# Field-interaction kernel: two-slot x split buffer, deeper W staging rings, and a rescheduled first tile

A Trainium2 kernel in raw Bass, reviewed for correctness before it was run.

## The reference

~~~python
import numpy as np
import jax
import jax.numpy as jnp
def _softmax(x, axis=-1):
    return jax.nn.softmax(x, axis=axis)
def _gelu(x):
    return jax.nn.gelu(x, approximate=True)
def _silu(x):
    return jax.nn.silu(x)
def _sigmoid(x):
    return jax.nn.sigmoid(x)
def _layernorm(x, axis=-1, eps=1e-5):
    m = jnp.mean(x, axis=axis, keepdims=True)
    v = jnp.var(x, axis=axis, keepdims=True)
    return (x - m) / jnp.sqrt(v + eps)
def _scatter_add(tgt, idx, src, axis=0):
    return tgt.at[idx].add(src)
def _segment_sum(src, seg, n):
    return jax.ops.segment_sum(src, seg, n)
kernel_name = 'mk_rec_standalone_d1_rec_57976f'
def setup_inputs(seed: int = 0):
    np.random.seed(seed)
    _w = jnp.asarray
    def _rec_inputs():
        import jax
        import jax.numpy as jnp
        _rk = jax.random.key(seed)
        r_x = 7.22013e-05 + 1.00017 * jax.random.normal(jax.random.fold_in(_rk, 1), (4096, 32, 64), jnp.float32)
        return r_x
    r_x = _rec_inputs()
    def _L0_rec_setup():
        import jax, jax.numpy as jnp
        import numpy as np
        from itertools import combinations
        NUM_FIELDS = 32
        DIM = 64
        BATCH = 4096
        _PAIRS = np.array(list(combinations(range(NUM_FIELDS), 2)), dtype=np.int32)
        IDX_I = jnp.asarray(_PAIRS[:, 0])
        IDX_J = jnp.asarray(_PAIRS[:, 1])
        key = jax.random.key(seed)
        k1, k2 = jax.random.split(key)
        P = _PAIRS.shape[0]
        x = jax.random.normal(k1, (BATCH, NUM_FIELDS, DIM), dtype=jnp.float32)
        W = jax.random.normal(k2, (P, DIM, DIM), dtype=jnp.float32) * (1.0 / np.sqrt(DIM))
        return {'x': x, 'W': W}
    _L0_rec_all = _L0_rec_setup()
    _L0_rec_in = {k: v for k, v in _L0_rec_all.items() if k in ('W', )}
    del _L0_rec_all
    return {
        "r_x": r_x,
        "L0_rec_W": _L0_rec_in["W"],
    }
def reference(r_x, L0_rec_W):
    import jax
    import jax.numpy as jnp
    def _L0_rec_ref(x, W):
        import jax, jax.numpy as jnp
        import numpy as np
        from itertools import combinations
        NUM_FIELDS = 32
        DIM = 64
        BATCH = 4096
        _PAIRS = np.array(list(combinations(range(NUM_FIELDS), 2)), dtype=np.int32)
        IDX_I = jnp.asarray(_PAIRS[:, 0])
        IDX_J = jnp.asarray(_PAIRS[:, 1])
        xi = x[:, IDX_I, :]
        xj = x[:, IDX_J, :]
        out = jnp.einsum('bpd,ped->bpe', xi, W) * xj
        return out
    y = _L0_rec_ref(r_x, L0_rec_W)
    return y
_drawn_inputs = setup_inputs
def setup_inputs(seed=0):
    import zlib
    import numpy as np
    out = dict(_drawn_inputs(seed))
    spreads = {}
    factors = {}
    for name, (base, spread) in spreads.items():
        noise = np.random.default_rng([zlib.crc32(name.encode()), seed]).standard_normal(out[name].shape)
        drawn = base * np.exp(spread * noise) if base else spread * noise
        out[name] = jnp.asarray(drawn.astype(out[name].dtype))
    for name, factor in factors.items():
        out[name] = (out[name] * factor).astype(out[name].dtype)
    return out
~~~

## The kernel before

This version passed the check below.

~~~python
from contextlib import ExitStack
import concourse.bass as bass
from concourse import mybir
def field_interaction_kernel(nc: bass.Bass, x_dram: bass.AP, w_dram: bass.AP, out_dram: bass.AP):
    fp32 = mybir.dt.float32
    fp32r = mybir.dt.float32r
    ALU = mybir.AluOpType
    P = 128
    BATCH, FIELDS, DIM = x_dram.shape
    PAIRS = w_dram.shape[0]
    TILES = BATCH // P
    SENDERS = FIELDS - 1
    assert PAIRS == FIELDS * (FIELDS - 1) // 2 and 2 * DIM == P and BATCH % (2 * P) == 0
    BANK = 512
    BANK_PAIRS = BANK // DIM
    CHUNK_PAIRS = 2 * BANK_PAIRS
    GROUPS = 16
    GROUP_PAIRS = PAIRS // GROUPS
    GROUP_COLS = GROUP_PAIRS * DIM
    CHUNKS = 2 * GROUPS
    assert PAIRS == GROUPS * GROUP_PAIRS and CHUNK_PAIRS < GROUP_PAIRS <= 2 * CHUNK_PAIRS
    PSUM_SLOTS = 3
    STORE_SLOTS = 4
    assert GROUPS % STORE_SLOTS == 0
    FILL_FIELDS = BANK // P
    FILLS = -(-SENDERS // FILL_FIELDS)
    FILL_SLOTS = 4
    FILL_BANKS = 2
    AHEAD = 2
    assert FILLS % FILL_SLOTS == 0 and AHEAD <= FILL_BANKS
    PIECES = 4
    PIECE_FILLS = FILLS // PIECES
    PIECE_FIELDS = PIECE_FILLS * FILL_FIELDS
    assert PIECE_FILLS == AHEAD
    W_RUN = 8
    W_ROWS = P * W_RUN
    W_HALF = W_RUN // 2
    W_BLOCKS = PAIRS * DIM // W_ROWS
    W_SLOTS = 3
    W_AHEAD = 2
    assert W_BLOCKS * W_ROWS == PAIRS * DIM and W_HALF * P == BANK and W_ROWS == CHUNK_PAIRS * DIM
    FIRST_STORE_SLOTS = STORE_SLOTS - 1
    FIRST_PSUM_SLOTS = PSUM_SLOTS - 1
    W_PSUM = PSUM_SLOTS - 1
    first_pair = [i * (2 * FIELDS - i - 1) // 2 for i in range(FIELDS)]
    def chunk_pairs(c):
        start = c // 2 * GROUP_PAIRS + c % 2 * CHUNK_PAIRS
        return start, min(start + CHUNK_PAIRS, (c // 2 + 1) * GROUP_PAIRS)
    def runs(start, end):
        found = []
        for i in range(SENDERS):
            a, b = max(start, first_pair[i]), min(end, first_pair[i + 1])
            if a < b:
                found.append((i, a, b - a))
        return found
    def fields_of(fill):
        return range(fill * FILL_FIELDS, min((fill + 1) * FILL_FIELDS, SENDERS))
    def chunk_of(pair):
        return next(c for c in range(CHUNKS) if pair < chunk_pairs(c)[1])
    first_chunk = [chunk_of(first_pair[fields_of(n)[0]]) for n in range(FILLS)]
    last_chunk = [chunk_of(first_pair[fields_of(n)[-1] + 1] - 1) for n in range(FILLS)]
    def piece(p):
        return slice(p * PIECE_FIELDS, min((p + 1) * PIECE_FIELDS, SENDERS))
    def store_slot(t, g):
        if isinstance(t, int) and t == 0:
            return FIRST_STORE_SLOTS if g == GROUPS - 1 else g % FIRST_STORE_SLOTS
        return g % STORE_SLOTS
    def stores_before(t, g):
        slot = store_slot(t, g)
        if isinstance(t, int) and t == 0:
            return sum(store_slot(0, f) == slot for f in range(g))
        in_first = sum(store_slot(0, f) == slot for f in range(GROUPS))
        return (t - 1) * (GROUPS // STORE_SLOTS) + (in_first + g // STORE_SLOTS)
    splits_in_step = {0: [(0, 1)], 1: [(0, 2)], 2: [(0, 3)], 4: [(1, 0)]}
    for p in range(1, PIECES):
        splits_in_step.setdefault(first_chunk[PIECE_FILLS * (p + 1) - 1 - AHEAD] + 1, []).append((1, p))
    x_view = x_dram.rearrange("b f d -> b (f d)")
    out_view = out_dram.rearrange("b p e -> b (p e)")
    w_view = w_dram.rearrange("p e d -> (p e) d").rearrange("(q r) d -> q (r d)", r=W_RUN)
    ctx = ExitStack()
    with ctx:
        def sbuf(name, shape, dtype=fp32):
            return ctx.enter_context(nc.sbuf_tensor(name, shape, dtype))
        def sem(name):
            return ctx.enter_context(nc.semaphore(name))
        w_t = sbuf("w_t", [P, PAIRS * DIM], fp32r)
        x_rows = sbuf("x_rows", [P, 2, FIELDS, DIM])
        x_split = sbuf("x_split", [P, SENDERS, 2, DIM])
        STRAIGHT, CROSSED = 0, 1
        x_t = sbuf("x_t", [P, FILL_SLOTS, 2, FILL_FIELDS * P], fp32r)
        identity = sbuf("identity", [P, P])
        w_raw_cols = W_SLOTS * W_RUN * DIM
        w_split_cols = W_SLOTS * W_HALF * 2 * DIM
        w_at = (STORE_SLOTS - 1) * GROUP_COLS
        store_ring = sbuf("store_ring", [P, max(STORE_SLOTS * GROUP_COLS, w_at + w_raw_cols + w_split_cols)])
        w_raw = store_ring[:, w_at:w_at + w_raw_cols].rearrange("p (s r d) -> p s r d", s=W_SLOTS, r=W_RUN)
        w_split = store_ring[:, w_at + w_raw_cols:w_at + w_raw_cols + w_split_cols] \
            .rearrange("p (s r h d) -> p s r h d", s=W_SLOTS, r=W_HALF, h=2)
        products = ctx.enter_context(nc.psum_tensor("products", [P, PSUM_SLOTS, 2 * BANK], fp32))
        transposes = ctx.enter_context(nc.psum_tensor("transposes", [P, FILL_BANKS, BANK], fp32))
        identity_zeroed = sem("identity_zeroed")
        identity_ready = sem("identity_ready")
        w_loaded = [sem(f"w_loaded{s}") for s in range(W_SLOTS)]
        w_hi_ready = sem("w_hi_ready")
        w_lo_ready = sem("w_lo_ready")
        w_transposed = sem("w_transposed")
        w_even_out = sem("w_even_out")
        w_odd_out = sem("w_odd_out")
        x_loaded = [sem(f"x_loaded{s}") for s in range(2)]
        x_hi_ready = sem("x_hi_ready")
        x_lo_ready = sem("x_lo_ready")
        fill_transposed = sem("fill_transposed")
        fill_ready = sem("fill_ready")
        chunk_ready = sem("chunk_ready")
        chunk_done = sem("chunk_done")
        stored = [sem(f"stored{s}") for s in range(STORE_SLOTS)]
        block = ctx.enter_context(nc.Block())
        def w_t_half(h):
            b, odd = divmod(h, 2)
            cols = w_t[:, b * W_ROWS:(b + 1) * W_ROWS].rearrange("p (q r) -> p q r", r=W_RUN)
            return cols[:, :, odd * W_HALF:(odd + 1) * W_HALF]
        def w_bank(h):
            return products[:, W_PSUM, h % 2 * BANK:(h % 2 + 1) * BANK]
        def w_raw_half(h):
            b, odd = divmod(h, 2)
            return w_raw[:, b % W_SLOTS, odd * W_HALF:(odd + 1) * W_HALF, :]
        @block.sync
        def _(sp):
            def load_w(b):
                if b >= W_SLOTS:
                    sp.wait_ge(w_lo_ready, 2 * (b - W_SLOTS + 1))
                sp.dma_start(w_raw[:, b % W_SLOTS, :, :].rearrange("p r d -> p (r d)"),
                             w_view[b * P:(b + 1) * P, :]).then_inc(w_loaded[b % W_SLOTS], 16)
            def load_x(t, s):
                sp.dma_start(x_rows[:, s, :, :].rearrange("p f d -> p (f d)"),
                             x_view[bass.ds(t * P, P), :]).then_inc(x_loaded[s], 16)
            def store(t, g):
                slot = store_slot(t, g)
                sp.wait_ge(chunk_done, t * CHUNKS + 2 * (g + 1))
                sp.dma_start(out_view[bass.ds(t * P, P), g * GROUP_COLS:(g + 1) * GROUP_COLS],
                             store_ring[:, slot * GROUP_COLS:(slot + 1) * GROUP_COLS]).then_inc(stored[slot], 16)
            LOADS_AHEAD = W_AHEAD + W_SLOTS
            load_w(0)
            load_x(0, 0)
            for b in range(1, LOADS_AHEAD):
                load_w(b)
            for c in range(CHUNKS):
                if c + LOADS_AHEAD < W_BLOCKS:
                    load_w(c + LOADS_AHEAD)
                if c == 1:
                    load_x(1, 1)
                if c % 2:
                    store(0, c // 2)
            load_x(2, 0)
            with sp.Fori(0, TILES // 2 - 2) as k:
                for s in (1, 0):
                    for g in range(GROUPS):
                        store(2 * k + 2 - s, g)
                    load_x(2 * k + 4 - s, s)
            for t in range(TILES - 3, TILES):
                for g in range(GROUPS):
                    store(t, g)
                if t == TILES - 3:
                    load_x(TILES - 1, 1)
            for slot in range(STORE_SLOTS):
                last_group = GROUPS - STORE_SLOTS + slot
                sp.wait_ge(stored[slot], 16 * (stores_before(TILES - 1, last_group) + 1))
        @block.gpsimd
        def _(pool):
            nc.gpsimd.memset(identity[:, :], 0.0).then_inc(identity_zeroed, 1)
            pool.wait_ge(identity_zeroed, 1)
            nc.gpsimd.affine_select(out=identity[:, :], in_=identity[:, :], compare_op=ALU.not_equal, fill=1.0,
                                    base=0, pattern=[[-1, P]], channel_multiplier=1).then_inc(identity_ready, 1)
            def w_lo(b):
                for h in (2 * b, 2 * b + 1):
                    pool.wait_ge(w_hi_ready, h + 1)
                    split = w_split[:, h % W_SLOTS, :, :, :]
                    nc.gpsimd.tensor_tensor(split[:, :, 1, :], w_raw_half(h), split[:, :, 0, :],
                                            ALU.subtract).then_inc(w_lo_ready, 1)
            def x_lo(t, s, p):
                pool.wait_ge(x_hi_ready, t * PIECES + p + 1)
                nc.gpsimd.tensor_tensor(x_split[:, piece(p), 1, :], x_rows[:, s, piece(p), :],
                                        x_split[:, piece(p), 0, :], ALU.subtract).then_inc(x_lo_ready, 1)
            w_lo(0)
            x_lo(0, 0, 0)
            for b in range(1, W_AHEAD + 1):
                w_lo(b)
            for c in range(CHUNKS):
                if c + W_AHEAD + 1 < W_BLOCKS:
                    w_lo(c + W_AHEAD + 1)
                for t, p in splits_in_step.get(c, []):
                    x_lo(t, t, p)
            with pool.Fori(0, TILES // 2 - 1) as k:
                for s in range(2):
                    for p in range(PIECES):
                        x_lo(2 * k + 2 + s, s, p)
        @block.scalar
        def _(act):
            def w_hi(b):
                act.wait_ge(w_loaded[b % W_SLOTS], 16 * (b // W_SLOTS + 1))
                for h in (2 * b, 2 * b + 1):
                    if h >= W_SLOTS:
                        act.wait_ge(w_transposed, h - W_SLOTS + 1)
                    nc.scalar.copy(w_split[:, h % W_SLOTS, :, 0, :].bitcast(fp32r),
                                   w_raw_half(h)).then_inc(w_hi_ready, 1)
            def w_out(b):
                h = 2 * b + 1
                act.wait_ge(w_transposed, h + 1)
                nc.scalar.copy(w_t_half(h), w_bank(h).rearrange("p (r q) -> p q r", q=P)).then_inc(w_odd_out, 1)
            def x_hi(s, p):
                nc.scalar.copy(x_split[:, piece(p), 0, :].bitcast(fp32r),
                               x_rows[:, s, piece(p), :]).then_inc(x_hi_ready, 1)
            def fill_out(t, n):
                slot, cols = n % FILL_SLOTS, len(fields_of(n)) * P
                act.wait_ge(fill_transposed, t * FILLS + n + 1)
                if not (isinstance(t, int) and t == 0 and n < FILL_SLOTS):
                    used = last_chunk[(n - FILL_SLOTS) % FILLS] + 1
                    act.wait_ge(chunk_ready, t * CHUNKS + used - (CHUNKS if n < FILL_SLOTS else 0))
                for way, start, lanes in ((STRAIGHT, 0, P), (CROSSED, 0, DIM), (CROSSED, DIM, DIM)):
                    source = DIM - start if way == CROSSED else start
                    last = nc.scalar.copy(x_t[start:start + lanes, slot, way, 0:cols],
                                          transposes[source:source + lanes, n % FILL_BANKS, 0:cols])
                last.then_inc(fill_ready, 1)
            def tile(t, k, s, last_tile):
                for n in range(FILLS):
                    fill_out(t, n)
                    if (n + 1) % PIECE_FILLS == 0 and not last_tile:
                        if n + 1 == PIECE_FILLS:
                            act.wait_ge(x_loaded[1 - s], 16 * (k + 1 + s))
                        x_hi(1 - s, n // PIECE_FILLS)
            w_hi(0)
            act.wait_ge(x_loaded[0], 16)
            x_hi(0, 0)
            for b in range(1, W_AHEAD):
                w_hi(b)
            for n in range(AHEAD):
                fill_out(0, n)
            w_out(0)
            w_hi(W_AHEAD)
            for b in range(1, W_AHEAD):
                w_out(b)
            for c in range(CHUNKS):
                if c + W_AHEAD + 1 < W_BLOCKS:
                    w_hi(c + W_AHEAD + 1)
                if c + W_AHEAD < W_BLOCKS:
                    w_out(c + W_AHEAD)
                for t, p in splits_in_step.get(c, []):
                    if (t, p) == (1, 0):
                        act.wait_ge(x_loaded[1], 16)
                    x_hi(t, p)
                for n in range(FILLS - AHEAD):
                    if first_chunk[n] == c:
                        fill_out(0, n + AHEAD)
            with act.Fori(0, TILES // 2 - 1) as k:
                tile(2 * k + 1, k, 1, False)
                tile(2 * k + 2, k + 1, 0, False)
            tile(TILES - 1, TILES // 2 - 1, 1, True)
        @block.vector
        def _(dve):
            def w_out(b):
                h = 2 * b
                dve.wait_ge(w_transposed, h + 1)
                nc.vector.tensor_copy(w_t_half(h), w_bank(h).rearrange("p (r q) -> p q r", q=P)).then_inc(w_even_out, 1)
            def chunk(t, s, c):
                first_tile = isinstance(t, int) and t == 0
                group = c // 2
                start, end = chunk_pairs(c)
                if c % 2 == 0 and not (first_tile and stores_before(t, group) == 0):
                    dve.wait_ge(stored[store_slot(t, group)], 16 * stores_before(t, group))
                dve.wait_ge(chunk_ready, t * CHUNKS + c + 1)
                slot = c % (FIRST_PSUM_SLOTS if first_tile else PSUM_SLOTS)
                for i, pair, count in runs(start, end):
                    j = i + 1 + pair - first_pair[i]
                    at = store_slot(t, group) * GROUP_COLS + (pair - group * GROUP_PAIRS) * DIM
                    last = nc.vector.tensor_tensor(
                        store_ring[:, at:at + count * DIM],
                        products[:, slot, (pair - start) * DIM:(pair - start + count) * DIM],
                        x_rows[:, s, j:j + count, :].rearrange("p f d -> p (f d)"), ALU.mult)
                last.then_inc(chunk_done, 1)
            for b in range(W_AHEAD):
                w_out(b)
            for c in range(CHUNKS):
                if c + W_AHEAD < W_BLOCKS:
                    w_out(c + W_AHEAD)
                chunk(0, 0, c)
            with dve.Fori(0, TILES // 2 - 1) as k:
                for s in (1, 0):
                    for c in range(CHUNKS):
                        chunk(2 * k + 2 - s, s, c)
            for c in range(CHUNKS):
                chunk(TILES - 1, 1, c)
        @block.tensor
        def _(pe):
            def w_transpose(b):
                for h in (2 * b, 2 * b + 1):
                    pe.wait_ge(w_lo_ready, h + 1)
                    if b >= 1:
                        pe.wait_ge(w_odd_out if h % 2 else w_even_out, b)
                    for r in range(W_HALF):
                        last = nc.tensor.transpose(w_bank(h)[:, r * P:(r + 1) * P],
                                                   w_split[:, h % W_SLOTS, r, :, :].rearrange("p h d -> p (h d)"),
                                                   identity[:, :])
                    last.then_inc(w_transposed, 1)
            def transpose_fill(t, n):
                if n % PIECE_FILLS == 0:
                    pe.wait_ge(x_lo_ready, t * PIECES + n // PIECE_FILLS + 1)
                for f, i in enumerate(fields_of(n)):
                    last = nc.tensor.transpose(transposes[:, n % FILL_BANKS, f * P:(f + 1) * P],
                                               x_split[:, i, :, :].rearrange("p h d -> p (h d)"), identity[:, :])
                last.then_inc(fill_transposed, 1)
            def chunk(t, c, last_tile):
                first_tile = isinstance(t, int) and t == 0
                start, end = chunk_pairs(c)
                slots = FIRST_PSUM_SLOTS if first_tile else PSUM_SLOTS
                slot = c % slots
                if c >= slots:
                    pe.wait_ge(chunk_done, t * CHUNKS + c - slots + 1)
                elif not first_tile and c < 2:
                    pe.wait_ge(chunk_done, t * CHUNKS - (1 - c))
                if first_tile and c < W_BLOCKS:
                    pe.wait_ge(w_even_out, c + 1)
                    pe.wait_ge(w_odd_out, c + 1)
                for bank in range(start, end, BANK_PAIRS):
                    for i, pair, count in runs(bank, min(bank + BANK_PAIRS, end)):
                        n, f = divmod(i, FILL_FIELDS)
                        if pair == first_pair[i] and f == 0:
                            pe.wait_ge(fill_ready, t * FILLS + n + 1)
                            if n + AHEAD < FILLS:
                                transpose_fill(t, n + AHEAD)
                            elif not last_tile:
                                transpose_fill(t + 1, n + AHEAD - FILLS)
                        at = (pair - start) * DIM
                        for way in (CROSSED, STRAIGHT):
                            last = nc.tensor.matmul(products[:, slot, at:at + count * DIM],
                                                    x_t[:, n % FILL_SLOTS, way, f * P:(f + 1) * P],
                                                    w_t[:, pair * DIM:(pair + count) * DIM],
                                                    start=way == CROSSED, stop=way == STRAIGHT)
                last.then_inc(chunk_ready, 1)
            pe.wait_ge(identity_ready, 1)
            for n in range(AHEAD):
                transpose_fill(0, n)
            for b in range(W_AHEAD):
                w_transpose(b)
            for c in range(CHUNKS):
                if c + W_AHEAD < W_BLOCKS:
                    w_transpose(c + W_AHEAD)
                chunk(0, c, False)
            with pe.Fori(1, TILES - 1) as t:
                for c in range(CHUNKS):
                    chunk(t, c, False)
            for c in range(CHUNKS):
                chunk(TILES - 1, c, True)
_INS = ["r_x", "L0_rec_W"]
def kernel(**inputs):
    import numpy as _np
    import concourse.bacc as _bacc
    from concourse import mybir as _mybir
    from concourse.bass_utils import run_bass_kernel_spmd as _run
    nc = _bacc.Bacc("TRN2", target_bir_lowering=False, num_devices=1)
    arrays, args = {}, []
    for name in _INS:
        a = _np.ascontiguousarray(inputs[name])
        arrays[f"in_{name}"] = a
        args.append(nc.dram_tensor(f"in_{name}", a.shape, _mybir.dt.from_np(a.dtype), kind="ExternalInput").ap())
    batch, _, dim = inputs["r_x"].shape
    pairs = inputs["L0_rec_W"].shape[0]
    args.append(nc.dram_tensor("out_dram", (batch, pairs, dim), _mybir.dt.from_np(_np.dtype("float32")),
                               kind="ExternalOutput").ap())
    field_interaction_kernel(nc, *args)
    r = _run(nc, [arrays], core_ids=[0])
    return r.results[0]["out_dram"]
~~~

## The change

The change shrinks the hi/lo split of x from all 31 sending fields to a ring of two eight-field pieces. ScalarE refills a piece once its fills have left PSUM. The freed SBUF deepens the W pipeline of the first tile to five raw-load slots and four split slots. The first tile's x transposes move to fixed chunk steps (`fill_step`), and W block 0 goes first, so that W and x work interleave evenly and the load of x tile 1 can come later.

~~~diff
--- before.py
+++ after.py
@@ -28,16 +28,18 @@
     FILL_BANKS = 2
     AHEAD = 2
     assert FILLS % FILL_SLOTS == 0 and AHEAD <= FILL_BANKS
     PIECES = 4
+    PIECE_SLOTS = 2
     PIECE_FILLS = FILLS // PIECES
     PIECE_FIELDS = PIECE_FILLS * FILL_FIELDS
     assert PIECE_FILLS == AHEAD
     W_RUN = 8
     W_ROWS = P * W_RUN
     W_HALF = W_RUN // 2
     W_BLOCKS = PAIRS * DIM // W_ROWS
-    W_SLOTS = 3
+    W_SLOTS = 5
+    W_SPLITS = 4
     W_AHEAD = 2
     assert W_BLOCKS * W_ROWS == PAIRS * DIM and W_HALF * P == BANK and W_ROWS == CHUNK_PAIRS * DIM
     FIRST_STORE_SLOTS = STORE_SLOTS - 1
     FIRST_PSUM_SLOTS = PSUM_SLOTS - 1
@@ -70,11 +72,14 @@
         if isinstance(t, int) and t == 0:
             return sum(store_slot(0, f) == slot for f in range(g))
         in_first = sum(store_slot(0, f) == slot for f in range(GROUPS))
         return (t - 1) * (GROUPS // STORE_SLOTS) + (in_first + g // STORE_SLOTS)
-    splits_in_step = {0: [(0, 1)], 1: [(0, 2)], 2: [(0, 3)], 4: [(1, 0)]}
-    for p in range(1, PIECES):
-        splits_in_step.setdefault(first_chunk[PIECE_FILLS * (p + 1) - 1 - AHEAD] + 1, []).append((1, p))
+    fill_step = {n: max(first_chunk[n - AHEAD] if n >= AHEAD else 0, 2 * n - 1) for n in range(1, FILLS)}
+    splits_in_step = {0: (0, 1)}
+    for n in range(PIECES):
+        done = fill_step[PIECE_FILLS * (n + 1) - 1]
+        splits_in_step[done + 1] = divmod(n + PIECE_SLOTS, PIECES)
+    assert len(splits_in_step) == PIECES + 1 and max(splits_in_step) < CHUNKS
     x_view = x_dram.rearrange("b f d -> b (f d)")
     out_view = out_dram.rearrange("b p e -> b (p e)")
     w_view = w_dram.rearrange("p e d -> (p e) d").rearrange("(q r) d -> q (r d)", r=W_RUN)
     ctx = ExitStack()
@@ -84,19 +89,19 @@
         def sem(name):
             return ctx.enter_context(nc.semaphore(name))
         w_t = sbuf("w_t", [P, PAIRS * DIM], fp32r)
         x_rows = sbuf("x_rows", [P, 2, FIELDS, DIM])
-        x_split = sbuf("x_split", [P, SENDERS, 2, DIM])
+        x_split = sbuf("x_split", [P, PIECE_SLOTS, PIECE_FIELDS, 2, DIM])
         STRAIGHT, CROSSED = 0, 1
         x_t = sbuf("x_t", [P, FILL_SLOTS, 2, FILL_FIELDS * P], fp32r)
         identity = sbuf("identity", [P, P])
         w_raw_cols = W_SLOTS * W_RUN * DIM
-        w_split_cols = W_SLOTS * W_HALF * 2 * DIM
+        w_split_cols = W_SPLITS * W_HALF * 2 * DIM
         w_at = (STORE_SLOTS - 1) * GROUP_COLS
         store_ring = sbuf("store_ring", [P, max(STORE_SLOTS * GROUP_COLS, w_at + w_raw_cols + w_split_cols)])
         w_raw = store_ring[:, w_at:w_at + w_raw_cols].rearrange("p (s r d) -> p s r d", s=W_SLOTS, r=W_RUN)
         w_split = store_ring[:, w_at + w_raw_cols:w_at + w_raw_cols + w_split_cols] \
-            .rearrange("p (s r h d) -> p s r h d", s=W_SLOTS, r=W_HALF, h=2)
+            .rearrange("p (s r h d) -> p s r h d", s=W_SPLITS, r=W_HALF, h=2)
         products = ctx.enter_context(nc.psum_tensor("products", [P, PSUM_SLOTS, 2 * BANK], fp32))
         transposes = ctx.enter_context(nc.psum_tensor("transposes", [P, FILL_BANKS, BANK], fp32))
         identity_zeroed = sem("identity_zeroed")
         identity_ready = sem("identity_ready")
@@ -114,8 +119,10 @@
         chunk_ready = sem("chunk_ready")
         chunk_done = sem("chunk_done")
         stored = [sem(f"stored{s}") for s in range(STORE_SLOTS)]
         block = ctx.enter_context(nc.Block())
+        def x_split_piece(p, half):
+            return x_split[:, p % PIECE_SLOTS, 0:piece(p).stop - piece(p).start, half, :]
         def w_t_half(h):
             b, odd = divmod(h, 2)
             cols = w_t[:, b * W_ROWS:(b + 1) * W_ROWS].rearrange("p (q r) -> p q r", r=W_RUN)
             return cols[:, :, odd * W_HALF:(odd + 1) * W_HALF]
@@ -146,9 +153,9 @@
                 load_w(b)
             for c in range(CHUNKS):
                 if c + LOADS_AHEAD < W_BLOCKS:
                     load_w(c + LOADS_AHEAD)
-                if c == 1:
+                if c == CHUNKS // 2:
                     load_x(1, 1)
                 if c % 2:
                     store(0, c // 2)
             load_x(2, 0)
@@ -173,24 +180,27 @@
                                     base=0, pattern=[[-1, P]], channel_multiplier=1).then_inc(identity_ready, 1)
             def w_lo(b):
                 for h in (2 * b, 2 * b + 1):
                     pool.wait_ge(w_hi_ready, h + 1)
-                    split = w_split[:, h % W_SLOTS, :, :, :]
+                    split = w_split[:, h % W_SPLITS, :, :, :]
                     nc.gpsimd.tensor_tensor(split[:, :, 1, :], w_raw_half(h), split[:, :, 0, :],
                                             ALU.subtract).then_inc(w_lo_ready, 1)
             def x_lo(t, s, p):
                 pool.wait_ge(x_hi_ready, t * PIECES + p + 1)
-                nc.gpsimd.tensor_tensor(x_split[:, piece(p), 1, :], x_rows[:, s, piece(p), :],
-                                        x_split[:, piece(p), 0, :], ALU.subtract).then_inc(x_lo_ready, 1)
+                nc.gpsimd.tensor_tensor(x_split_piece(p, 1), x_rows[:, s, piece(p), :],
+                                        x_split_piece(p, 0), ALU.subtract).then_inc(x_lo_ready, 1)
             w_lo(0)
             x_lo(0, 0, 0)
             for b in range(1, W_AHEAD + 1):
                 w_lo(b)
             for c in range(CHUNKS):
                 if c + W_AHEAD + 1 < W_BLOCKS:
                     w_lo(c + W_AHEAD + 1)
-                for t, p in splits_in_step.get(c, []):
+                if c in splits_in_step:
+                    t, p = splits_in_step[c]
                     x_lo(t, t, p)
+            for p in range(PIECE_SLOTS, PIECES):
+                x_lo(1, 1, p)
             with pool.Fori(0, TILES // 2 - 1) as k:
                 for s in range(2):
                     for p in range(PIECES):
                         x_lo(2 * k + 2 + s, s, p)
@@ -198,18 +208,18 @@
         def _(act):
             def w_hi(b):
                 act.wait_ge(w_loaded[b % W_SLOTS], 16 * (b // W_SLOTS + 1))
                 for h in (2 * b, 2 * b + 1):
-                    if h >= W_SLOTS:
-                        act.wait_ge(w_transposed, h - W_SLOTS + 1)
-                    nc.scalar.copy(w_split[:, h % W_SLOTS, :, 0, :].bitcast(fp32r),
+                    if h >= W_SPLITS:
+                        act.wait_ge(w_transposed, h - W_SPLITS + 1)
+                    nc.scalar.copy(w_split[:, h % W_SPLITS, :, 0, :].bitcast(fp32r),
                                    w_raw_half(h)).then_inc(w_hi_ready, 1)
             def w_out(b):
                 h = 2 * b + 1
                 act.wait_ge(w_transposed, h + 1)
                 nc.scalar.copy(w_t_half(h), w_bank(h).rearrange("p (r q) -> p q r", q=P)).then_inc(w_odd_out, 1)
             def x_hi(s, p):
-                nc.scalar.copy(x_split[:, piece(p), 0, :].bitcast(fp32r),
+                nc.scalar.copy(x_split_piece(p, 0).bitcast(fp32r),
                                x_rows[:, s, piece(p), :]).then_inc(x_hi_ready, 1)
             def fill_out(t, n):
                 slot, cols = n % FILL_SLOTS, len(fields_of(n)) * P
                 act.wait_ge(fill_transposed, t * FILLS + n + 1)
@@ -223,35 +233,37 @@
                 last.then_inc(fill_ready, 1)
             def tile(t, k, s, last_tile):
                 for n in range(FILLS):
                     fill_out(t, n)
-                    if (n + 1) % PIECE_FILLS == 0 and not last_tile:
-                        if n + 1 == PIECE_FILLS:
+                    if (n + 1) % PIECE_FILLS == 0:
+                        later, p = divmod(n // PIECE_FILLS + PIECE_SLOTS, PIECES)
+                        if later and p == 0 and not last_tile:
                             act.wait_ge(x_loaded[1 - s], 16 * (k + 1 + s))
-                        x_hi(1 - s, n // PIECE_FILLS)
+                        if not later or not last_tile:
+                            x_hi((s + later) % 2, p)
             w_hi(0)
             act.wait_ge(x_loaded[0], 16)
             x_hi(0, 0)
+            w_out(0)
             for b in range(1, W_AHEAD):
                 w_hi(b)
-            for n in range(AHEAD):
-                fill_out(0, n)
-            w_out(0)
+            fill_out(0, 0)
             w_hi(W_AHEAD)
             for b in range(1, W_AHEAD):
                 w_out(b)
             for c in range(CHUNKS):
                 if c + W_AHEAD + 1 < W_BLOCKS:
                     w_hi(c + W_AHEAD + 1)
                 if c + W_AHEAD < W_BLOCKS:
                     w_out(c + W_AHEAD)
-                for t, p in splits_in_step.get(c, []):
+                if c in splits_in_step:
+                    t, p = splits_in_step[c]
                     if (t, p) == (1, 0):
                         act.wait_ge(x_loaded[1], 16)
                     x_hi(t, p)
-                for n in range(FILLS - AHEAD):
-                    if first_chunk[n] == c:
-                        fill_out(0, n + AHEAD)
+                for n in range(1, FILLS):
+                    if fill_step[n] == c:
+                        fill_out(0, n)
             with act.Fori(0, TILES // 2 - 1) as k:
                 tile(2 * k + 1, k, 1, False)
                 tile(2 * k + 2, k + 1, 0, False)
             tile(TILES - 1, TILES // 2 - 1, 1, True)
@@ -297,17 +309,19 @@
                     if b >= 1:
                         pe.wait_ge(w_odd_out if h % 2 else w_even_out, b)
                     for r in range(W_HALF):
                         last = nc.tensor.transpose(w_bank(h)[:, r * P:(r + 1) * P],
-                                                   w_split[:, h % W_SLOTS, r, :, :].rearrange("p h d -> p (h d)"),
+                                                   w_split[:, h % W_SPLITS, r, :, :].rearrange("p h d -> p (h d)"),
                                                    identity[:, :])
                     last.then_inc(w_transposed, 1)
             def transpose_fill(t, n):
                 if n % PIECE_FILLS == 0:
                     pe.wait_ge(x_lo_ready, t * PIECES + n // PIECE_FILLS + 1)
                 for f, i in enumerate(fields_of(n)):
+                    p, at = divmod(i, PIECE_FIELDS)
                     last = nc.tensor.transpose(transposes[:, n % FILL_BANKS, f * P:(f + 1) * P],
-                                               x_split[:, i, :, :].rearrange("p h d -> p (h d)"), identity[:, :])
+                                               x_split[:, p % PIECE_SLOTS, at, :, :].rearrange("p h d -> p (h d)"),
+                                               identity[:, :])
                 last.then_inc(fill_transposed, 1)
             def chunk(t, c, last_tile):
                 first_tile = isinstance(t, int) and t == 0
                 start, end = chunk_pairs(c)
@@ -325,9 +339,10 @@
                         n, f = divmod(i, FILL_FIELDS)
                         if pair == first_pair[i] and f == 0:
                             pe.wait_ge(fill_ready, t * FILLS + n + 1)
                             if n + AHEAD < FILLS:
-                                transpose_fill(t, n + AHEAD)
+                                if not first_tile:
+                                    transpose_fill(t, n + AHEAD)
                             elif not last_tile:
                                 transpose_fill(t + 1, n + AHEAD - FILLS)
                         at = (pair - start) * DIM
                         for way in (CROSSED, STRAIGHT):
@@ -336,15 +351,20 @@
                                                     w_t[:, pair * DIM:(pair + count) * DIM],
                                                     start=way == CROSSED, stop=way == STRAIGHT)
                 last.then_inc(chunk_ready, 1)
             pe.wait_ge(identity_ready, 1)
-            for n in range(AHEAD):
-                transpose_fill(0, n)
-            for b in range(W_AHEAD):
+            w_transpose(0)
+            transpose_fill(0, 0)
+            for b in range(1, W_AHEAD):
                 w_transpose(b)
             for c in range(CHUNKS):
                 if c + W_AHEAD < W_BLOCKS:
                     w_transpose(c + W_AHEAD)
+                for n in range(1, FILLS):
+                    if fill_step[n] == c:
+                        if n >= FILL_BANKS:
+                            pe.wait_ge(fill_ready, n - FILL_BANKS + 1)
+                        transpose_fill(0, n)
                 chunk(0, c, False)
             with pe.Fori(1, TILES - 1) as t:
                 for c in range(CHUNKS):
                     chunk(t, c, False)
~~~

## The check

The check is the build for the chip, then a run in the instruction-level simulator with its race detector on. The run must end, and the outputs must be finite and agree with the reference within bounds. The ways it can end:

A. it passes
B. a data race: two accesses to the same memory (SBUF, PSUM or DRAM) that nothing orders, a PSUM bank conflict among them
C. a semaphore race: a wait that different increments can meet, or an increment or clear that is not ordered with a wait and can change what the wait sees
D. deadlock or hang: instructions wait on each other for ever, whether the build finds the cycle, the simulator stops, or the run times out
E. NaN or inf turns up in an output or on the way
F. wrong values: finite, but they differ from the reference by more than the check allows
G. a read of memory that was never written or still holds another tile's data, or an access out of bounds
H. the build refuses the kernel: no space, an operand or instruction that the hardware rules do not allow, or a check of the builder such as low-precision accumulation
I. the chip stops the program with an error

## The review, before the run

Constants: TILES 32, CHUNKS 32, FILLS 8, PIECES 4, PIECE_FIELDS 8, W_BLOCKS 31. `first_chunk` is 0, 7, 14, 19, 24, 27, 30, 31. `last_chunk` is 7, 14, 19, 24, 27, 30, 31, 31. `fill_step` for fills 1 to 7 is 1, 3, 7, 14, 19, 24, 27. `splits_in_step` is 0:(0,1), 2:(0,2), 8:(0,3), 20:(1,0), 28:(1,1), so its assert holds.

**x_split reuse (least trusted place).** ScalarE writes half 0, GpSimd writes half 1, and TensorE reads both. `x_hi` has no wait of its own. Its order comes from the preceding `act.wait_ge(fill_transposed, t * FILLS + n + 1)` in `fill_out`.
- In tile 0, (0,2) reuses slot 0 at step 2, after `fill_out(0,1)` at step 1. (0,3) follows fill 3 (7 then 8), (1,0) follows fill 5 (19 then 20), and (1,1) follows fill 7 (27 then 28).
- In `tile`, n = 1, 3, 5, 7 gives (t,2), (t,3), (t+1,0), (t+1,1). Each follows the last fill of the piece two earlier.
- GpSimd's overwrite of half 1 is ordered through `x_hi_ready`. Its earlier read of half 0 is ordered through `x_lo_ready`, then TensorE, then `fill_transposed`.

**Counts.** `x_hi` runs 6 + 30·4 + 2 = 128 times. `x_lo` runs 6 + 2 + 15·8 = 128 times, in the same piece order. The two extra `x_lo(1, 1, p)` calls match tile 1's pieces 2 and 3. The `x_loaded[1 - s]` wait at 16·(k+1+s) still names tile t+1's load.

**Transpose banks.** Tile 0 fills no longer follow the wait inside `chunk`. The new `pe.wait_ge(fill_ready, n - FILL_BANKS + 1)` proves that fill n−2 has left the bank. Fills (1,0) and (1,1) are still issued in chunks 30 and 31, after `fill_ready` 7 and 8. Their transposes need `x_lo_ready` 5, which step 20 supplies. The `elif not last_tile` still belongs to the outer `if`.

**x_t reuse.** In tile 0, fills 4 to 7 wait for `chunk_ready` 8, 15, 20, 25 at steps 14, 19, 24, 27. TensorE issued those chunks in earlier steps. Every fill step precedes the first chunk that uses the fill.

**W rings.** `load_w(b)` into slot b%5 waits for `w_lo_ready` 2(b−4), after both readers of the old block. Each `w_loaded` semaphore has one DMA in flight. A split slot is h%4 in `w_hi`, `w_lo` and `w_transpose` alike. `w_hi` waits for `w_transposed` h−3, so half h−4 has been read.

**Store ring overlay.** w_raw spans columns 5952–8512 and w_split 8512–10560. Store slot 3 spans 5952–7936. Tile 0 uses it only for group 15. Chunk 30 first needs `w_even_out` and `w_odd_out` at 31, so every W staging access is finished by then.

**Deadlock.**
- ScalarE's early `w_out(0)` needs only `w_hi(0)`, `w_lo(0)` and `w_transpose(0)`, which TensorE now issues first.
- `fill_out(0,0)` needs `x_lo(0,0,0)`, which GpSimd runs right after `w_lo(0)`.
- At step c, `w_hi(c+3)` needs block c+1 transposed, and TensorE did that at c−1. `w_transpose(c+2)` needs `w_out(c+1)`, which ScalarE and VectorE did at c−1.
- `load_x(1,1)` at c = 16 comes after a store needing `chunk_done` 16 and a load needing `w_lo_ready` 38. Neither depends on ScalarE's wait at step 20.
- In later tiles, x for t+1 is loaded after `chunk_done` reaches 32t. ScalarE asks for it only after fill 5 of tile t.

**x_rows.** `load_x(t+2)` follows the last chunk of tile t. That chunk needed fill 7, so all of tile t's splits are finished.

**Space and shapes.** Bytes per partition are 126976 + 16384 + 8192 + 16384 + 512 + 42240 = 210688, against 212224 before. The Trainium skill's "SBUF — State Buffer" gives about 208 KiB usable, which is 212992. Piece 3 writes and reads seven fields, so its stale eighth row is never touched. Split access patterns keep their rank and inner run.

**PSUM and numerics.** Product slots, start flags, hi/lo arithmetic and dtypes are unchanged. Slot 2 is handed to tile 1 after the last W evacuation.

Chances: A 0.93, B 0.02, C 0.01, D 0.02, E 0.003, F 0.007, G 0.004, H 0.005, I 0.001.

Forecast: A

## The result

The version passed the check.

## Which parts matter

Each of these was run through the same check:

- the change without its part at lines 150 to 193 (from `if c == 1:`) of the kernel before: was refused by the build ("IndexError: slice (Some(0), Some(8), None) for dimension 1 is out of range [0, 2] for [128, 2, 8, 2, 64] /   line 386, in kernel: field_interaction_kernel(nc, *args) /   line 175, in field_interaction_kernel: @block.gpsimd")
- the change without its part at lines 202 to 230 (from `if h >= W_SLOTS:`) of the kernel before: was refused by the build ("IndexError: slice (Some(0), Some(8), None) for dimension 1 is out of range [0, 2] for [128, 2, 8, 2, 64] /   line 387, in kernel: field_interaction_kernel(nc, *args) /   line 207, in field_interaction_kernel: @block.scalar")
- the change without its part at lines 308 to 347 (from `last = nc.tensor.transpose(transposes[:, n % FILL_BANKS, f * P:(f + 1)`) of the kernel before: was refused by the build ("ValueError: Input dims and shape must have the same length. input_dims = [["p"], ["h"], ["d"]], input_shape = [128, 8, 2, 64] /   line 381, in kernel: field_interaction_kernel(nc, *args) /   line 304, in field_interaction_kernel: @block.tensor")

## Why

The pass agrees with the reading below. The three runs with a part left out settle little about ordering. Two stop with an IndexError on `[128, 2, 8, 2, 64]` and one with a ValueError over `[128, 8, 2, 64]`. They show only that GpSimd, ScalarE and TensorE must all address the new `x_split` shape. None reached the simulator, so each claim about order rests on the full version's pass and on the code.

**Reuse of the two x split slots.** `x_hi` waits for nothing itself. ScalarE runs in program order, and `act.wait_ge(fill_transposed, t * FILLS + n + 1)` in the preceding `fill_out` shows that TensorE has read the piece being replaced. In `tile`, pieces are refilled after n = 1, 3, 5 and 7 (after 1 and 3 alone in the last tile). These are the last fills of pieces 0 to 3, and `divmod(n // PIECE_FILLS + PIECE_SLOTS, PIECES)` names the piece two later, which has the same slot.

In tile 0 the rule is `splits_in_step[done + 1]`. The `+ 1` is needed because ScalarE's loop runs the split before `fill_out` within a step. With key `done`, piece (0,2) would be written in step 1 ahead of `fill_out(0,1)`. Only fill 0 would then be known to be transposed, while fill 1 may not yet have read slot 0 (not run).

**The low half.** GpSimd overwrites half 1 only after `x_hi_ready`, so it inherits the same order. TensorE waits for `x_lo_ready` at the first fill of each piece.

**Counts across the loops.** ScalarE issues 6 + 30·4 + 2 = 128 `x_hi`, and GpSimd issues 6 + 2 + 15·8 = 128 `x_lo`. The two come from `for p in range(PIECE_SLOTS, PIECES): x_lo(1, 1, p)`. Without it GpSimd would have made 6 increments and would wait for `x_hi_ready` 9. TensorE, at tile 1's fill 4, would wait for `x_lo_ready` 7. ScalarE, at `fill_out(1, 4)`, would wait for that fill. That is a deadlock (not run).

**Transpose banks in tile 0.** Fills 1 to 7 now run at steps 1, 3, 7, 14, 19, 24 and 27, each before that step's chunk. Fills 3 to 7 therefore run ahead of the chunk that used to supply the wait; fill 1 takes an unused bank. `pe.wait_ge(fill_ready, n - FILL_BANKS + 1)` shows directly that ScalarE has emptied the bank. For fill 2, chunk 0 has already waited for fill 0. For later fills, the `w_odd_out` waits in `w_transpose` imply the same through ScalarE's order. Whether the detector would accept that indirect path alone is not settled.

**The nested test.** `if not first_tile:` sits inside `if n + AHEAD < FILLS:`. Merged into one condition, tile 0 would fall into the `elif` and call `transpose_fill(1, -6)` (not run).

**Deeper W rings.** A load into slot b%5 waits for `w_lo_ready` 2(b−4), which follows both readers of the old block. `act.wait_ge(w_transposed, h - W_SPLITS + 1)` proves that half h−4 has been transposed. The `% W_SPLITS` index is the same in writer, subtractor and transpose.

**Overlay and space.** Staging fills columns 5952 to 10560, and store slot 3 fills 5952 to 7936. In tile 0 only group 15 uses that slot. Its first chunk, 30, waits for `w_even_out` and `w_odd_out` at 31, when all staging reads are over. The deeper rings cost 6144 bytes per partition, and the smaller `x_split` frees 7680. The old `x_split` with the new rings would need 218368 bytes, above the roughly 212992 that the Trainium skill's "SBUF — State Buffer" calls usable (not run).

## On a chip

The pass does not show that the new first-tile schedule is faster, nor how closely the chip's fp32r rounding follows the simulator's in the hi and lo split; nothing shown covers either. The orders themselves rest on semaphore waits and each engine's program order in the code, not on timing.

## The review in hindsight

The forecast of A was right. The deciding step was naming the reuse of `x_split` as the least trusted place and closing it with numbers. The review listed each refill against the `fill_out` that precedes it, in tile 0 and in `tile`. It then counted 128 increments on both sides, including the two extra `x_lo(1, 1, p)` calls.

The conclusion from the per-partition byte sum, that the buffers fit, also held: the build accepted the kernel.

The review rests the tile 0 transpose banks on the new `fill_ready` wait, which is a sound basis by itself. For fill 2 chunk 0's wait, and for later fills the `w_odd_out` waits with ScalarE's program order, imply the same order; the review did not need them.

## What to carry to other kernels

When a full buffer becomes a small ring, list every refill with the wait that proves every reader of that slot, on each engine, is done, and check the order of statements inside one loop step as well as the step number. When work moves across a loop boundary, count producer and consumer increments over prologue, loop and tail. All engines that index the buffer must change together; here each left-out part failed at the build on the new shape.
